# A change to a kernel

A Trainium2 kernel in raw Bass. Each change is traced through the code before it is run; then its result is given, and at the end why.

## The inputs

From the reference program:

~~~python
kernel_name = 'mk_gnn_ffn_d1_gnn_r8_d13a0a'
~~~

The reference program's inputs, by name, type and shape:

~~~text
x: float32 [6250, 256]
src: int32 [206250]
dst: int32 [206250]
edge_type_8: int32 [206250]
node_type_5: int32 [6250]
L0_gnn_basis0: float32 [4, 256, 256]
L0_gnn_comp0: float32 [8, 4]
L0_gnn_root0: float32 [256, 256]
L0_gnn_bias0: float32 [256]
L0_gnn_basis1: float32 [4, 256, 256]
L0_gnn_comp1: float32 [8, 4]
L0_gnn_root1: float32 [256, 256]
L0_gnn_bias1: float32 [256]
L0_gnn_lin_w: float32 [5, 256, 256]
L0_gnn_lin_b: float32 [5, 256]
L0_ffn_gamma: float32 [256]
L0_ffn_beta: float32 [256]
L0_ffn_Wr: float32 [256, 8]
L0_ffn_br: float32 [8]
L0_ffn_W1: float32 [8, 256, 512]
L0_ffn_b1: float32 [8, 512]
L0_ffn_W2: float32 [8, 512, 256]
L0_ffn_b2: float32 [8, 256]
~~~

## The kernel

This version passes the check below. Parts that the changes do not touch are left out, as marked.

~~~python
from contextlib import ExitStack
import itertools
import concourse.bass as bass
from concourse import mybir
ALU = mybir.AluOpType
ACT = mybir.ActivationFunctionType
AX = mybir.AxisListType
F32 = mybir.dt.float32
BF16 = mybir.dt.bfloat16
I32 = mybir.dt.int32
U32 = mybir.dt.uint32
P = 128
N, D, E, R, NBASIS, TYPES = 6250, 256, 206250, 8, 4, 5
EXPERTS, HID = 8, 512
EPS = 1e-5
HALVES = D // P
HCH = HID // P
BD = 64
SLOTS = BD * R
BLOCKS = -(-N // BD)
PAIRS = -(-N // P)
# ... lines 22 to 24 left out
START = 1
RUN = 3
TILES = 18
# ... lines 28 to 32 left out
GROUP = 7
# ... lines 34 to 37 left out
MIXES = R * NBASIS
# ... lines 39 to 46 left out
class Chain:
    def __init__(self, eng, sem):
        self.eng, self.sem, self.base, self.n = eng, sem, 0, 0
    def begin(self, base):
        self.base, self.n = base, 0
    def link(self, ins):
        self.n += 1
        ins.then_inc(self.sem, 1)
        self.eng.wait_ge(self.sem, self.base + self.n)
def build(nc, x, src, dst, etype, ntype, basis0, comp0, root0, bias0, basis1, comp1, root1, bias1,
          lin_w, lin_b, gamma, beta, Wr, br, W1, b1, W2, b2, out):
    with ExitStack() as ctx:
        def sb(name, shape, dt):
            return ctx.enter_context(nc.sbuf_tensor(name, shape, dt))
        def sem(name):
            return ctx.enter_context(nc.semaphore(name))
# ... lines 63 to 67 left out
        idx_d = dram("idx_d", (P, BLOCKS, TILES), I32)
        rel_d = dram("rel_d", (P, BLOCKS, TILES), F32)
# ... lines 70 to 72 left out
        featT = sb("featT", [P, HALVES, NPAD], F32)
        slot = sb("slot", [P, TILES, PARTS * D], BF16)
        basis_sb = sb("basis_sb", [P, NBASIS, HALVES, D], F32)
        mixed = sb("mixed", [P, NBASIS, HALVES, P], F32)
        scaled = sb("scaled", [P, HALVES, R, P], F32)
        ffn_w = sb("ffn_w", [P, HALVES * EXPERTS * HID + EXPERTS * HCH * D], F32)
        w1_sb = ffn_w[:, 0:HALVES * EXPERTS * HID].rearrange("p (e k h) -> p e k h", e=EXPERTS, k=HALVES)
        w2_sb = ffn_w[:, HALVES * EXPERTS * HID:].rearrange("p (e c d) -> p e c d", e=EXPERTS, c=HCH)
        linw_sb = sb("linw_sb", [P, TYPES, HALVES, D], F32)
        root_sb = sb("root_sb", [P, 2, HALVES, D], F32)
        wr_sb = sb("wr_sb", [P, HALVES, EXPERTS], F32)
        small = sb("small", [P, 96], F32)
        bias_sb = [small[:, 0:2], small[:, 2:4]]
        gamma_sb, beta_sb = small[:, 4:6], small[:, 6:8]
# ... lines 87 to 89 left out
        b2_sb = sb("b2_sb", [EXPERTS, D], F32)
        br_sb = sb("br_sb", [1, EXPERTS], F32)
        ident = sb("ident", [P, P], F32)
# ... lines 93 to 95 left out
        iota8 = sb("iota8", [P, EXPERTS], F32)
        pid = sb("pid", [P, 1], F32)
        hot = sb("hot", [P, 2, TILES, COLS], BF16)
        idx = sb("idx", [P, 2, TILES], I32)
        rel = sb("rel", [P, 2, TILES], F32)
        off = sb("off", [1, 2, WORDS], I32)
        inv = sb("inv", [P, 2, SLOTS], F32)
        hcur = sb("hcur", [P, HALVES, P], F32)
# ... lines 104 to 109 left out
        tmaskT = sb("tmaskT", [TYPES, P], F32)
        x1 = sb("x1", [P, D], F32)
        zn = sb("zn", [P, D], F32)
        stats = sb("stats", [P, 6], F32)
        mv = sb("mv", [P, 2], F32)
        rstd = sb("rstd", [P, 1], F32)
# ... lines 116 to 127 stand in the diff
        def carve(t, at, n):
            return t[:, at:at + n]
        GW = GROUP * D
        xg = [carve(ffn_w, i * GW, GW).rearrange("p (t d) -> p t d", t=GROUP) for i in range(2)]
        xn = [carve(ffn_w, (2 + i) * GW, GW).rearrange("p (t d) -> p t d", t=GROUP) for i in range(2)]
        grest = carve(ffn_w, 4 * GW, GW).rearrange("p (t d) -> p t d", t=GROUP)
# ... lines 134 to 148 left out
        idx_all = carve(ffn_w, 5 * GW + PARTS * GW, BLOCKS * TILES).bitcast(I32).rearrange(
            "p (b t) -> p b t", t=TILES)
        rel_all = late[:, 0:BLOCKS * TILES].rearrange("p (b t) -> p b t", t=TILES)
        first = mixed[:, :, :, :].rearrange("p b k n -> p (b k n)")[0:BLOCKS, 0:5 * TILES].rearrange(
            "p (a t) -> p a t", a=5)
        first_i, low_i = first[:, 0, :].bitcast(I32), first[:, 1, :].bitcast(I32)
        base = first[:, 2, :]
        word = first[:, 3, 0:WORDS]
        word_i = first[:, 4, 0:WORDS].bitcast(I32)
# ... lines 158 to 161 left out
        before = x1[:, P:P + BLOCKS]
# ... lines 163 to 181 left out
        in_window = carve(early, 2 * CAP, BLOCKS * TILES).rearrange("p (b t) -> p b t", t=TILES)
# ... lines 183 to 185 left out
        bank = [ctx.enter_context(nc.psum_tensor(f"bank{i}", [P, 512], F32)) for i in range(8)]
        S = bank[0:2]
        T, T2, C = bank[2], bank[3], bank[4]
# ... lines 189 to 191 left out
        LG = T2[:, 384:384 + EXPERTS]
# ... lines 193 to 223 left out
        margin_done = sem("margin_done")
# ... lines 225 to 233 left out
        gathered = [sem(f"gathered{k}") for k in range(TILES)]
        used = {k: sem(f"used{k}") for k in range(RUN - 1, TILES, RUN)}
# ... lines 236 to 242 left out
        root_added = sem("root_added")
# ... lines 244 to 249 left out
        inv_in = [sem(f"inv_in{i}") for i in range(2)]
        node_in = sem("node_in")
        mask_done = sem("mask_done")
        lin_ps = sem("lin_ps")
        lin_acc = sem("lin_acc")
# ... lines 255 to 260 stand in the diff
        wfT_ps = sem("wfT_ps")
        wfT_done = sem("wfT_done")
        h_ps = sem("h_ps")
        h_act = sem("h_act")
        y_ps = sem("y_ps")
        y_acc = sem("y_acc")
# ... lines 267 to 287 left out
        def summed(eng, G, h, back=0):
            eng.wait_ge(used[TILES - 1], G * 2 + (START + h + 1 - back))
# ... lines 290 to 298 left out
        def _(sp):
            sp.sem_inc(y_acc, 2 * START)
            sp.sem_inc(out_done, 16 * START)
            for q in (sc_ready, relu_done, rest_done, b2_added, mid_done, lo_done, znT_done, lin_acc, feat_saved, *used.values()):
                sp.sem_inc(q, START)
            for i, a in enumerate((dst, etype, src)):
                sp.dma_start(raw[:, i, :], a.rearrange("(p c) -> p c", p=EROWS)).then_inc(raw_in[i], 16)
            def load_group(i, g):
                if not isinstance(g, int) or g >= 2:
                    sp.wait_ge(g_norm, g - 1)
                if isinstance(g, int) and g == GROUPS - 1:
                    base = g * GROUP * P
                    sp.dma_start(xg[i][:, 0:GROUP - 1, :], x[base:base + (GROUP - 1) * P, :].rearrange(
                        "(t p) d -> p t d", p=P)).then_inc(xg_in[i], 16)
                    sp.dma_start(xg[i][0:LAST, GROUP - 1, :], x[N - LAST:N, :]).then_inc(xg_in[i], 16)
                else:
                    src_ap = x_g[g] if isinstance(g, int) else x_g[bass.ds(g, 1), :, :, :].rearrange(
# ... lines 316 to 320 left out
            for i, a in enumerate((key_d, src_d)):
# ... lines 322 to 338 left out
            sp.dma_start(wr_sb[:, :, :], Wr.rearrange("(k p) e -> p k e", p=P)).then_inc(weights_in, 16)
# ... lines 340 to 363 left out
            def plain():
                sp.sem_inc(sp_waited, 1)
# ... lines 366 to 392 left out
            def store_inv(p):
                sp.wait_ge(sc_ready, p * 2 + (START + 2))
# ... lines 395 to 426 left out
            def load_inv(h, G, p):
                sp.wait_ge(sc_ready, G * 2 + (START + h - 1))
                sp.dma_start(inv[:, h, :], inv_p[bass.ds(p, 1), h, :].rearrange(
                    "a s -> (a s)").partition_broadcast(P)).then_inc(inv_in[h], 16)
            def load_nodes(p, n=P):
                sp.wait_ge(lin_acc, START + 6 * p)
# ... lines 433 to 448 left out
            sp.wait_ge(out_done, 16 * (START + PAIRS))
        @block.gpsimd
        def _(gp):
            def plain():
                gp.sem_inc(pool_waited, 1)
# ... lines 454 to 467 left out
            gp.memset(ident[:, :], 0.0).then_inc(s_const, 1)
# ... lines 469 to 497 left out
            def general_sums(layer):
# ... lines 499 to 505 left out
                with gp.Fori(0, STEPS) as i:
# ... lines 507 to 515 left out
                    gp.indirect_dma_start(out=sums_d, out_offset=bass.IndirectOffsetOnAxis(ap=g_dest, axis=0),
                                          in_=g_sum, in_offset=None, compute_op=ALU.add).then_inc(added, 16)
# ... lines 518 to 533 left out
        def _(act_):
            sc = nc.scalar
            def norm_group(i, g):
                act_.wait_ge(g_var, g + 1)
                sc.activation(gvar[:, :], gvar[:, :], ACT.Sqrt, bias=eps_col[:, :]).then_inc(g_std, 1)
                act_.wait_ge(g_stat, g + 1)
                if not isinstance(g, int) or g >= 2:
                    act_.wait_ge(g_Tc, g - 1)
                    act_.wait_ge(g_rest, g - 1)
                for t in range(GROUP):
                    last = sc.activation(xn[i][:, t, :], xg[i][:, t, :], ACT.Identity,
                                         bias=gshift[:, i, t:t + 1], scale=grstd[:, i, t:t + 1])
                last.then_inc(g_norm, 1)
                act_.wait_ge(g_norm, g + 1)
                if not isinstance(g, int) or g >= 2:
                    act_.wait_ge(g_out[i], 8 * (g - i))
                sc.activation(gparts[i][:, :, 0, :], xn[i], ACT.Copy).then_inc(g_hi, 1)
                for j in range(4):
                    n = min(4, 2 * GROUP - 4 * j) // 2
                    act_.wait_ge(g_T, g * 4 + j + 1)
                    node = g * (GROUP * P) + j * 2 * P
                    for k in range(HALVES):
                        last = sc.activation(featT[:, k, bass.ds(node, n * P)],
                                             bank[j][:, k * n * P:(k + 1) * n * P], ACT.Copy)
# ... lines 558 to 560 left out
            with act_.Fori(1, (GROUPS - 1) // 2) as g2:
# ... lines 562 to 564 left out
            act_.wait_ge(weights_in, 16 * N_WEIGHTS)
            def relu(layer, G, p):
                if layer == 0:
                    act_.wait_ge(tr_done, G + 1)
                    act_.wait_ge(hT_done, p)
                    act_.wait_ge(feat_saved, START + p)
                else:
                    act_.wait_ge(root_added, p + 1)
                for k in range(HALVES):
                    summed_up = T[:, k * P:(k + 1) * P] if layer == 0 else hcur[:, k, :]
                    last = sc.activation(hcur[:, k, :], summed_up, ACT.Relu,
                                         bias=bias_sb[layer][:, k:k + 1])
                last.then_inc(relu_done, 1)
            def publish(p):
                act_.wait_ge(hT_done, p + 1)
                act_.wait_ge(parts_out, p * 16)
                sc.activation(parts[:, 0, :], T2[:, 0:D], ACT.Copy).then_inc(hi_done, 1)
                act_.wait_ge(rest_done, START + p + 1)
                sc.activation(parts[:, 1, :], rest[:, :], ACT.Copy).then_inc(mid_done, 1)
                act_.wait_ge(lo_done, START + p + 1)
                act_.wait_ge(mid_done, START + p + 1)
                act_.dma_start(tab_p[bass.ds(p, 1), :, :].rearrange("a p d -> (a p) d"),
                               parts[:, :, :].rearrange("p q d -> p (q d)")).then_inc(parts_out, 16)
            relu(0, 0, 0)
            publish(0)
            with act_.Fori(1, PAIRS) as p:
                relu(0, p, p)
                publish(p)
            def gelu(r, e):
                act_.wait_ge(h_ps, r * EXPERTS + e + 1)
                if e >= 2:
                    act_.wait_ge(y_ps, r * EXPERTS + e - 1)
                for c in range(HCH):
                    last = sc.activation(act[:, e % 2, c, :], HP[e % 2][:, c * P:(c + 1) * P], ACT.Gelu,
                                         bias=b1_sb[:, e * HCH + c:e * HCH + c + 1])
                last.then_inc(h_act, 1)
# ... lines 601 to 638 stand in the diff
        def _(dve):
            v = nc.vector
            ch = Chain(dve, s_dve)
            chg = Chain(dve, s_general)
            def plain(at=0):
                v.memset(idle[:, at:at + 1], 0.0)
# ... lines 645 to 647 left out
            v.scalar_tensor_tensor(out=edge_f[0], in0=raw[:, 0, :], scalar=float(R), in1=raw[:, 1, :],
                                   op0=ALU.mult, op1=ALU.add).then_inc(edges_f, 1)
# ... lines 650 to 655 left out
            ch.link(v.tensor_scalar(found[B, 0:1], T[B, 0:1], -1.0, 0.0, ALU.add, ALU.max))
            v.tensor_copy(row_i[B, :], found[B, 0:1]).then_inc(row_ready, 1)
            def group_stats(i, g):
                dve.wait_ge(xg_in[i], 8 * (g - i) + 16 + (16 if isinstance(g, int) and g == GROUPS - 1 else 0))
                if not isinstance(g, int) or g >= 1:
                    dve.wait_ge(g_norm, g)
                plain()
# ... lines 663 to 665 left out
                plain()
# ... lines 667 to 672 left out
                v.scalar_tensor_tensor(out=gshift[:, i, :], in0=gmv[:, :, 0], scalar=-1.0,
                                       in1=grstd[:, i, :], op0=ALU.mult, op1=ALU.mult).then_inc(g_stat, 1)
            def group_parts(i, g):
                dve.wait_ge(g_hi, g + 1)
                if not isinstance(g, int) or g >= 1:
# ... lines 678 to 688 left out
            ch.link(v.tensor_reduce(found[B, 1:2], rows, AX.X, ALU.add))
            ch.link(v.scalar_tensor_tensor(out=found[B, 2:3], in0=found[B, 0:1], scalar=float(ECOLS),
                                           in1=found[B, 1:2], op0=ALU.mult, op1=ALU.add))
# ... lines 692 to 698 left out
            ch.link(v.tensor_tensor(base, first_i, low_i, ALU.subtract))
            ch.link(v.memset(base[:, 0:1], 0.0))
# ... lines 701 to 722 left out
            dve.wait_ge(win_copied, TILES // 2)
# ... lines 724 to 753 left out
            def general_sums(layer):
                dve.wait_ge(below_made, layer + 1)
                with dve.Fori(0, STEPS) as i:
# ... lines 757 to 763 left out
                    v.tensor_reduce(g_tmp[:, 0:1], before_me, AX.X, ALU.add).then_inc(same_ready, 1)
# ... lines 765 to 767 left out
                    v.scalar_tensor_tensor(out=g_dest, in0=g_tmp[:, 2:3], scalar=g_tmp[:, 1:2], in1=spare_row,
                                           op0=ALU.mult, op1=ALU.add).then_inc(dest_ready, 1)
                    dve.wait_ge(edge_sum, n + 1)
                    v.tensor_copy(g_sum, T2[:, 0:MCOLS]).then_inc(edge_sum_out, 1)
                    assert chg.n == 3
            def mix_bases(layer, G, first=0, last_=MIXES):
                if first == 0:
                    if not isinstance(G, int) or G > 0:
                        dve.wait_ge(tr_done, G)
                    dve.wait_ge(sc_ready, G * 2 + (START + 2))
                for j in range(first, last_):
                    r, b = divmod(j, NBASIS)
                    s = comp_sb[layer][:, r * NBASIS + b:r * NBASIS + b + 1]
                    if r == 0:
                        ins = v.tensor_scalar(mixed[:, b, :, :], scaled[:, :, r, :], s, None, ALU.mult)
                    else:
                        ins = v.scalar_tensor_tensor(out=mixed[:, b, :, :], in0=scaled[:, :, r, :],
                                                     scalar=s, in1=mixed[:, b, :, :], op0=ALU.mult, op1=ALU.add)
                    if b == NBASIS - 1 and r < R - 1:
                        ch.link(ins)
                if last_ == MIXES:
                    ins.then_inc(mixed_ready, 1)
            def one_hots(h, G):
                with dve.If(general):
                    pass
                with dve.Else():
                    one_hots_fast(h, G)
            def one_hots_fast(h, G):
                dve.wait_ge(idx_in[h], G * 48 + 48)
                summed(dve, G, h, back=2)
                v.tensor_tensor(hot[:, h, :, :], iota_b[:, :].unsqueeze(1).broadcast_to([P, TILES, COLS]),
                                rel[:, h, :].unsqueeze(2).broadcast_to([P, TILES, COLS]),
                                ALU.is_equal).then_inc(hot_ready, 1)
            def scale(layer, h, G, p):
                summed(dve, G, h)
                iv = inv[:, h, :]
                if layer == 0:
                    dve.wait_ge(inv_out, p * 16)
                    ch.link(v.tensor_scalar(iv, C[:, :], 1.0, None, ALU.max))
                    ch.link(v.reciprocal(iv, iv))
                else:
                    dve.wait_ge(inv_in[h], p * 16 + 16)
                if h == 0:
                    dve.wait_ge(mixed_ready, G)
                for k in range(HALVES):
                    last = v.tensor_tensor(
                        scaled[:, k, :, h * BD:(h + 1) * BD].rearrange("p r n -> p n r"),
                        S[k][:, :].rearrange("p (n r) -> p n r", r=R),
                        iv.rearrange("p (n r) -> p n r", r=R), ALU.mult)
                last.then_inc(sc_ready, 1)
            def save(p):
                dve.wait_ge(root_ps, p + 1)
                v.tensor_copy(featT[:, :, bass.ds(p * P, P)],
                              ROOTED[:, 0:D].rearrange("p (k n) -> p k n", k=HALVES)).then_inc(feat_saved, 1)
                dve.wait_ge(hi_done, p + 1)
                dve.wait_ge(mid_done, START + p)
                dve.wait_ge(lo_done, START + p)
                v.tensor_tensor(rest[:, :], T2[:, 0:D], parts[:, 0, :], ALU.subtract).then_inc(rest_done, 1)
                dve.wait_ge(mid_done, START + p + 1)
                v.tensor_tensor(parts[:, 2, :], rest[:, :], parts[:, 1, :], ALU.subtract).then_inc(lo_done, 1)
            def layer_norm(dst_, src_, count):
                plain()
                ch.link(v.bn_stats(stats[:, :], src_))
                plain()
                v.bn_aggr(mv[:, :], stats[:, :]).then_inc(ln_var, 1)
                dve.wait_ge(ln_std, count)
                ch.link(v.reciprocal(rstd[:, :], std[:, :]))
                return v.tensor_scalar(dst_, src_, mv[:, 0:1], rstd[:, 0:1], ALU.subtract, ALU.mult)
            def add_root(p):
                dve.wait_ge(tr_done, p + (PAIRS + 1))
                v.tensor_tensor(hcur[:, :, :], T[:, 0:D].rearrange("p (k n) -> p k n", k=HALVES),
                                featT[:, :, bass.ds(p * P, P)], ALU.add).then_inc(root_added, 1)
            def masks(p):
                dve.wait_ge(node_in, p * 48 + 48)
                v.tensor_scalar(tmask[:, :], iota8[:, 0:TYPES], ntcol[:, 0:1], None, ALU.is_equal)
                v.tensor_scalar(tmaskT[:, :], ntrow[:, :], pid[0:TYPES, 0:1], None,
                                ALU.is_equal).then_inc(mask_done, 1)
                dve.wait_ge(mask_done, p + 1)
            def typed(q):
                for j in range(TYPES + 1):
                    dve.wait_ge(lin_ps, q * 6 + j + 1)
                    acc = xcur if j == 0 else x1
                    s = tmask[:, j:j + 1] if j < TYPES else 1.0
                    v.scalar_tensor_tensor(out=x1[:, :], in0=YP[j % 2][:, 0:D], scalar=s, in1=acc[:, :],
                                           op0=ALU.mult, op1=ALU.add).then_inc(lin_acc, 1)
                    dve.wait_ge(lin_acc, START + q * 6 + j + 1)
                dve.wait_ge(znT_done, START + q)
                ch.link(layer_norm(zn[:, :], x1[:, :], q * 2 + 1))
                layer_norm(zn[:, :], zn[:, :], q * 2 + 2).then_inc(zn_done, 1)
            def margin(p):
                dve.wait_ge(lg_done, p + 1)
                v.tensor_copy(lg[:, :], LG).then_inc(lg_read, 1)
                dve.wait_ge(lg_read, p + 1)
                plain()
                ch.link(v.max(top[:, :], lg[:, :]))
                plain()
                ch.link(v.max_index(topi[:, :], top[:, :], lg[:, :]))
                v.tensor_copy(topf[:, :], topi[:, 0:2])
                v.tensor_tensor(soft[:, 0:1], top[:, 0:1], top[:, 1:2], ALU.subtract).then_inc(margin_done, 1)
            def route(p):
# ... lines 868 to 877 stand in the diff
                if e == 0:
                    dve.wait_ge(out_done, r * 16 + 16 * START)
                    plain(2)
                acc = x1 if e == 0 else o
                v.scalar_tensor_tensor(out=o[:, :], in0=YP[e % 2][:, 0:D], scalar=wfull[:, 0, e:e + 1],
                                       in1=acc[:, :], op0=ALU.mult, op1=ALU.add).then_inc(y_acc, 1)
                if e < EXPERTS - 1:
                    dve.wait_ge(y_acc, r * EXPERTS + (2 * START + e + 1))
                if e == 6:
                    dve.wait_ge(b2_ps, r + 1)
                    v.tensor_tensor(o[:, :], o[:, :], T[:, 0:D], ALU.add).then_inc(b2_added, 1)
                    dve.wait_ge(b2_added, START + r + 1)
            def first_layer():
                one_hots(0, 0)
                one_hots(1, 0)
                for h in range(2):
                    scale(0, h, 0, 0)
                    if h == 0:
                        one_hots(0, 1)
                mix_bases(0, 0)
                one_hots(1, 1)
                base = ch.base + ch.n
                def body(p, more=True):
                    scale(0, 0, p, p)
                    if more:
                        one_hots(0, p + 1)
                    scale(0, 1, p, p)
                    save(p - 1)
                    mix_bases(0, p)
                    if more:
                        one_hots(1, p + 1)
                per = 4 + (R - 1)
                with dve.Fori(1, PAIRS - 1) as p:
                    ch.begin(p * per + (base - per))
                    body(p)
                    assert ch.n == per, ch.n
                ch.begin(base + per * (PAIRS - 2))
# ... lines 915 to 963 stand in the diff
            with dve.If(general):
                general_sums(0)
            first_layer()
            with dve.If(general):
                general_sums(1)
            second_layer()
        @block.tensor
        def _(pe):
# ... lines 972 to 976 left out
            def turn_group(i, g):
                pe.wait_ge(g_norm, g + 1)
                pe.wait_ge(g_Tc, g)
                for j in range(4):
                    n = min(4, 2 * GROUP - 4 * j) // 2
                    for k in range(HALVES):
                        for a in range(n):
                            last = t.transpose(bank[j][:, (k * n + a) * P:(k * n + a + 1) * P],
                                               xn[i][:, 2 * j + a, k * P:(k + 1) * P], ident[:, :])
# ... lines 986 to 990 left out
            for j in range(TILES // 2):
                if j >= 2:
                    pe.wait_ge(win_copied, j - 1)
                for a in range(2):
                    k = 2 * j + a
                    t.transpose(bank[4 + j % 2][:, a * 256:a * 256 + BLOCKS], win[:, 0, k * P:(k + 1) * P],
                                ident[0:BLOCKS, 0:BLOCKS])
                    last = t.transpose(bank[4 + j % 2][:, a * 256 + P:a * 256 + P + BLOCKS],
                                       win[:, 1, k * P:(k + 1) * P], ident[0:BLOCKS, 0:BLOCKS])
                last.then_inc(win_T, 1)
            pe.wait_ge(win_copied, TILES // 2)
# ... lines 1002 to 1007 left out
            t.matmul(C[0:1, P:P + BLOCKS], has_last, ident[0:BLOCKS, 0:BLOCKS], start=True, stop=True)
# ... lines 1009 to 1013 left out
            def general_sums(layer):
                with pe.Fori(0, STEPS) as i:
                    n = i + layer * STEPS
                    pe.wait_ge(edge_in, n * 32 + 32)
                    t.matmul(T[:, 0:P], g_key.broadcast_to([P, P]), ident[:, :], start=True,
# ... lines 1019 to 1021 left out
                    t.matmul(T2[:, D:MCOLS], same, ones_b[:, 0:1], start=True, stop=True)
                    for q in range(PARTS):
                        last = t.matmul(T2[:, 0:D], same, g_rows[:, q * D:(q + 1) * D], start=(q == 0),
                                        stop=(q == PARTS - 1))
                    last.then_inc(edge_sum, 1)
            def aggregate_general(layer, h, G):
                pe.wait_ge(sc_ready, G * 2 + (START + h))
# ... lines 1029 to 1036 left out
                last.then_inc(used[TILES - 1], 1)
            loads = itertools.count()
            class Block:
                def __init__(self, layer, n, h=None):
# ... lines 1041 to 1045 left out
                    pe.wait_ge(sc_ready, n + START)
                    pe.wait_ge(hot_ready, n + 1)
                    self.full = 16 * n + 16 if static else pe.snap(n * 16 + 16, min_val=16)
                def more(self, count):
                    for k in range(self.k, self.k + count):
                        self.tile(k)
                    self.k += count
                def tile(self, k):
# ... lines 1054 to 1069 left out
                    if self.layer == 0:
                        t.matmul(C[:, at], ones_b[:, :], oh, start=(k == 0), stop=(k == TILES - 1),
                                 skip_group_check=True)
                    for f in range(HALVES):
                        for q in range(PARTS):
                            last = t.matmul(S[f][:, at],
                                            slot[:, k, q * D + f * P:q * D + (f + 1) * P], oh,
                                            start=(k == 0 and q == 0), stop=(k == TILES - 1 and q == PARTS - 1),
# ... lines 1078 to 1080 left out
            class WholeBlock:
                def __init__(self, layer, G, h):
                    self.args, self.done = (layer, h, G), False
                def more(self, count):
                    if not self.done:
                        aggregate_general(*self.args)
                    self.done = True
            def transform(layer, G, p):
                pe.wait_ge(mixed_ready, G + 1)
                if layer == 0:
                    pe.wait_ge(relu_done, START + p)
                elif not isinstance(p, int) or p > 1:
                    pe.wait_ge(b2_added, p)
                for o_ in range(HALVES):
                    n = 0
                    for k in range(HALVES):
                        if layer == 0:
                            t.matmul(T[:, o_ * P:(o_ + 1) * P], root_sb[:, 0, k, o_ * P:(o_ + 1) * P],
                                     featT[:, k, bass.ds(p * P, P)], start=(k == 0), stop=False)
                        for b in range(NBASIS):
                            n += 1
                            last = t.matmul(T[:, o_ * P:(o_ + 1) * P], basis_sb[:, b, k, o_ * P:(o_ + 1) * P],
                                            mixed[:, b, k, :], start=(layer == 1 and n == 1),
                                            stop=(n == NBASIS * HALVES))
                last.then_inc(tr_done, 1)
            def turn(p):
                pe.wait_ge(relu_done, START + p + 1)
                pe.wait_ge(rest_done, START + p)
                for k in range(HALVES):
                    last = t.transpose(T2[:, k * P:(k + 1) * P], hcur[:, k, :], ident[:, :])
                last.then_inc(hT_done, 1)
                pe.wait_ge(feat_saved, START + p)
                for o_ in range(HALVES):
                    for k in range(HALVES):
                        last = t.matmul(ROOTED[:, o_ * P:(o_ + 1) * P], root_sb[:, 1, k, o_ * P:(o_ + 1) * P],
                                        hcur[:, k, :], start=(k == 0), stop=(k == HALVES - 1))
                last.then_inc(root_ps, 1)
            def typed(q, j, r):
                if j == 0:
                    pe.wait_ge(relu_done, START + q + (PAIRS + 1))
                    pe.wait_ge(mask_done, q + 1)
# ... lines 1122 to 1128 stand in the diff
                    last = t.matmul(Y, hcur[:, 1, :], linw_sb[:, j, 1, :], start=False, stop=True)
                else:
                    last = t.matmul(Y, tmaskT[:, :], linb_sb[:, :], start=True, stop=True)
                last.then_inc(lin_ps, 1)
            def turn_normed(q):
                pe.wait_ge(zn_done, q + 1)
                for k in range(HALVES):
# ... lines 1136 to 1146 stand in the diff
                    for k in range(HALVES):
                        last = t.matmul(HP[e % 2][:, c * P:(c + 1) * P], w1_sb[:, e, k, c * P:(c + 1) * P],
                                        xnT[:, k, :], start=(k == 0), stop=(k == HALVES - 1))
                if half == 1:
                    last.then_inc(h_ps, 1)
# ... lines 1152 to 1159 stand in the diff
                    last = t.matmul(YP[e % 2][:, 0:D], act[:, e % 2, c, :], w2_sb[:, e, c, :],
# ... lines 1161 to 1167 stand in the diff
                            up(r, e, half)
                        more(tiles[half])
# ... lines 1170 to 1211 stand in the diff
                general_sums(0)
                for h in range(2):
                    aggregate_general(0, h, 0)
                pe.wait_ge(basis_in[0], 16)
                with pe.Fori(1, PAIRS) as p:
                    aggregate_general(0, 0, p)
                    transform(0, p - 1, p - 1)
                    aggregate_general(0, 1, p)
                    turn(p - 1)
            with pe.Else():
                pe.wait_ge(basis_in[0], 16)
                with pe.Fori(0, BLOCKS) as n:
                    Block(0, n).more(TILES)
                    with pe.If(n > 1):
                        p = ((n >> 1) - 1).with_bounds(min_val=0, max_val=PAIRS - 2)
                        with pe.If((n & 1) == 0):
                            transform(0, p, p)
                        with pe.Else():
                            turn(p)
            transform(0, PAIRS - 1, PAIRS - 1)
            turn(PAIRS - 1)
            def weights_ready():
                pe.wait_ge(basis_in[1], 16)
# ... lines 1235 to 1247 stand in the diff
            with pe.Else():
                second_layer(lambda p, h: Block(1, p * 2 + (BLOCKS + h), h))
            dense(r=PAIRS - 1)
_INS = ['x', 'src', 'dst', 'edge_type_8', 'node_type_5', 'L0_gnn_basis0', 'L0_gnn_comp0', 'L0_gnn_root0',
        'L0_gnn_bias0', 'L0_gnn_basis1', 'L0_gnn_comp1', 'L0_gnn_root1', 'L0_gnn_bias1', 'L0_gnn_lin_w',
# ... lines 1253 to 1269 left out
~~~

## The check

Each version is built for the chip and then run in the instruction-level simulator with its race detector on. The run must end, and the outputs must be finite and agree with the reference within bounds. A version can fail by a data race, a semaphore race, a deadlock, NaN or inf, wrong values, a read of memory that it has not written, or a refusal by the build. The simulator fills memory that was never written with NaN and refuses most reads of bytes that still belong to an earlier tile.

## Change 1, to the kernel above

~~~diff
--- before.py
+++ after.py
@@ -116,12 +116,13 @@
         idle = sb("idle", [P, 4], F32)
         std = sb("std", [P, 1], F32)
         xnT = sb("xnT", [P, HALVES, P], F32)
+        xnext = sb("xnext", [P, HALVES, P], F32)
         lg = sb("lg", [P, EXPERTS], F32)
         top = sb("top", [P, 8], F32)
         topi = sb("topi", [P, 8], U32)
         topf = sb("topf", [P, 2], F32)
         soft = sb("soft", [P, 4], F32)
-        wfull = sb("wfull", [P, 2, EXPERTS], F32)
+        wfull = sb("wfull", [P, 3, EXPERTS], F32)
         wfT = sb("wfT", [EXPERTS, P], F32)
         act = sb("act", [P, 2, HCH, P], F32)
         o = sb("o", [P, D], F32)
@@ -255,6 +256,7 @@
         zn_done = sem("zn_done")
         znT_done = sem("znT_done")
         xnT_done = sem("xnT_done")
+        xnext_done = sem("xnext_done")
         lg_done = sem("lg_done")
         lg_read = sem("lg_read")
         wf_done = sem("wf_done")
@@ -601,38 +603,47 @@
             def deviation(q, i):
                 act_.wait_ge(ln_var, q * 2 + i + 1)
                 sc.activation(std[:, :], mv[:, 1:2], ACT.Sqrt, bias=eps_col[:, :]).then_inc(ln_std, 1)
-            def dense(q=None, r=None, n=P):
+            def dense(a=None, r=None, n=P):
                 if r is not None:
-                    act_.wait_ge(margin_done, r + 1)
+                    gelu(r, 0)
+                    gelu(r, 1)
+                if a is not None:
+                    relu(1, a + PAIRS, a)
+                if r is not None:
+                    gelu(r, 2)
+                if a is not None:
+                    deviation(a, 0)
+                    deviation(a, 1)
+                if r is not None:
+                    gelu(r, 3)
+                if a is not None:
+                    act_.wait_ge(znT_done, START + a + 1)
+                    if not isinstance(a, int) or a > 0:
+                        act_.wait_ge(lg_done, a)
+                    for k in range(HALVES):
+                        last = sc.activation(xnext[:, k, :], T2[:, k * P:(k + 1) * P], ACT.Identity,
+                                             bias=beta_sb[:, k:k + 1], scale=gamma_sb[:, k:k + 1])
+                    last.then_inc(xnext_done, 1)
+                if r is not None:
+                    gelu(r, 4)
+                if a is not None:
+                    act_.wait_ge(margin_done, a + 1)
                     sc.activation(soft[:, 1:2], soft[:, 0:1], ACT.Tanh, scale=0.5).then_inc(tanh_done, 1)
-                    for e in range(4):
-                        gelu(r, e)
+                if r is not None:
+                    gelu(r, 5)
+                    gelu(r, 6)
                     act_.wait_ge(wfT_ps, r + 1)
                     sc.activation(wfT[:, :], T2[0:EXPERTS, 256:256 + P], ACT.Copy).then_inc(wfT_done, 1)
-                    for e in range(4, 6):
-                        gelu(r, e)
-                if q is not None:
-                    relu(1, q + PAIRS, q)
-                if r is not None:
-                    gelu(r, 6)
-                if q is not None:
-                    deviation(q, 0)
-                if r is not None:
                     gelu(r, 7)
-                if q is not None:
-                    deviation(q, 1)
-                    act_.wait_ge(znT_done, START + q + 1)
-                    for k in range(HALVES):
-                        last = sc.activation(xnT[:, k, :], T2[:, k * P:(k + 1) * P], ACT.Identity,
-                                             bias=beta_sb[:, k:k + 1], scale=gamma_sb[:, k:k + 1])
-                    last.then_inc(xnT_done, 1)
+                if a is not None:
+                    act_.wait_ge(xnext_done, a + 1)
+                    sc.activation(xnT[:, :, :], xnext[:, :, :], ACT.Copy).then_inc(xnT_done, 1)
                 if r is not None:
                     act_.wait_ge(y_acc, 2 * START + (r + 1) * EXPERTS)
                     act_.dma_start(out[bass.ds(r * P, n), :], o[0:n, :]).then_inc(out_done, 16)
-            dense(q=0)
-            with act_.Fori(2, PAIRS) as p:
-                dense(q=p - 1, r=p - 2)
-            dense(q=PAIRS - 1, r=PAIRS - 2)
+            dense(a=0)
+            with act_.Fori(2, PAIRS + 1) as p:
+                dense(a=p - 1, r=p - 2)
             dense(r=PAIRS - 1, n=LAST)
             act_.wait_ge(out_done, 16 * (START + PAIRS))
         @block.vector
@@ -868,10 +879,11 @@
                 dve.wait_ge(tanh_done, p + 1)
                 v.tensor_scalar(soft[:, 2:3], soft[:, 1:2], 0.5, 0.5, ALU.mult, ALU.add)
                 ch.link(v.tensor_scalar(soft[:, 3:4], soft[:, 1:2], -0.5, 0.5, ALU.mult, ALU.add))
-                v.tensor_scalar(wfull[:, 0, :], iota8[:, :], topf[:, 0:1], soft[:, 2:3], ALU.is_equal, ALU.mult)
+                v.tensor_scalar(wfull[:, 2, :], iota8[:, :], topf[:, 0:1], soft[:, 2:3], ALU.is_equal, ALU.mult)
                 ch.link(v.tensor_scalar(wfull[:, 1, :], iota8[:, :], topf[:, 1:2], soft[:, 3:4],
                                         ALU.is_equal, ALU.mult))
-                v.tensor_tensor(wfull[:, 0, :], wfull[:, 0, :], wfull[:, 1, :], ALU.add).then_inc(wf_done, 1)
+            def take_weights(p):
+                v.tensor_tensor(wfull[:, 0, :], wfull[:, 2, :], wfull[:, 1, :], ALU.add).then_inc(wf_done, 1)
                 dve.wait_ge(wf_done, p + 1)
             def expert(r, e):
                 dve.wait_ge(y_ps, r * EXPERTS + e + 1)
@@ -915,49 +927,60 @@
                 body(PAIRS - 1, more=False)
                 save(PAIRS - 1)
             def second_layer():
-                def body(q=None, r=None, p=None):
-                    if p is not None:
+                def body(a=None, r=None, y=None, x=None):
+                    if x is not None:
                         plain(1)
-                        one_hots(0, p + PAIRS)
+                        one_hots(0, x + PAIRS)
+                    if a is not None:
+                        add_root(a)
+                        masks(a)
                     if r is not None:
-                        margin(r)
-                    if p is not None:
-                        plain(3)
-                        one_hots(1, p + PAIRS)
+                        expert(r, 0)
+                        expert(r, 1)
+                    if a is not None:
+                        typed(a)
                     if r is not None:
-                        route(r)
-                    for e, (first, last_) in enumerate(((0, 12), (12, 20), (20, 28), (28, MIXES))):
-                        if q is not None:
-                            mix_bases(1, q + PAIRS, first, last_)
+                        expert(r, 2)
+                    if y is not None:
+                        scale(1, 1, y + PAIRS, y)
+                        mix_bases(1, y + PAIRS, 0, 4)
+                    if a is not None:
+                        margin(a)
+                    if y is not None:
+                        mix_bases(1, y + PAIRS, 4, 8)
+                    if r is not None:
+                        expert(r, 3)
+                    if a is not None:
+                        route(a)
+                    for e, (first, last_) in ((4, (8, 16)), (5, (16, 24)), (6, (24, MIXES))):
+                        if y is not None:
+                            mix_bases(1, y + PAIRS, first, last_)
                         if r is not None:
                             expert(r, e)
-                    if p is not None:
-                        scale(1, 0, p + PAIRS, p)
-                    if r is not None:
-                        expert(r, 4)
-                    if q is not None:
-                        add_root(q)
-                        masks(q)
-                    if r is not None:
-                        expert(r, 5)
-                    if q is not None:
-                        typed(q)
-                    if r is not None:
-                        expert(r, 6)
-                    if p is not None:
-                        scale(1, 1, p + PAIRS, p)
+                    if x is not None:
+                        plain(3)
+                        one_hots(1, x + PAIRS)
+                        scale(1, 0, x + PAIRS, x)
                     if r is not None:
                         expert(r, 7)
-                body(p=0)
-                body(q=0, p=1)
+                    if a is not None:
+                        take_weights(a)
+                plain(1)
+                one_hots(0, PAIRS)
+                plain(3)
+                one_hots(1, PAIRS)
+                scale(1, 0, PAIRS, 0)
+                body(y=0, x=1)
+                body(a=0, y=1, x=2)
                 base = ch.base + ch.n
                 per = 5 + 4 + (R - 1)
-                with dve.Fori(2, PAIRS) as p:
+                with dve.Fori(2, PAIRS - 1) as p:
                     ch.begin(p * per + (base - 2 * per))
-                    body(q=p - 1, r=p - 2, p=p)
+                    body(a=p - 1, r=p - 2, y=p, x=p + 1)
                     assert ch.n == per, ch.n
-                ch.begin(base + per * (PAIRS - 2))
-                body(q=PAIRS - 1, r=PAIRS - 2)
+                ch.begin(base + per * (PAIRS - 3))
+                body(a=PAIRS - 2, r=PAIRS - 3, y=PAIRS - 1)
+                body(a=PAIRS - 1, r=PAIRS - 2)
                 body(r=PAIRS - 1)
             dve.wait_ge(weights_in, 16 * N_WEIGHTS)
             dve.wait_ge(tables_out, 48)
@@ -1122,7 +1145,7 @@
                 if j >= 2:
                     pe.wait_ge(lin_acc, START + q * 6 + (j - 1))
                 elif r is not None:
-                    pe.wait_ge(y_acc, r * EXPERTS + (2 * START + 5 + j))
+                    pe.wait_ge(y_acc, r * EXPERTS + (2 * START + 1 + j))
                 Y = YP[j % 2][:, 0:D]
                 if j < TYPES:
                     t.matmul(Y, hcur[:, 0, :], linw_sb[:, j, 0, :], start=True, stop=False)
@@ -1136,11 +1159,15 @@
                     last = t.transpose(T2[:, k * P:(k + 1) * P], zn[:, k * P:(k + 1) * P], ident[:, :])
                 last.then_inc(znT_done, 1)
             def logits(q):
-                pe.wait_ge(xnT_done, q + 1)
+                pe.wait_ge(xnext_done, q + 1)
+                if not isinstance(q, int) or q > 0:
+                    pe.wait_ge(lg_read, q)
                 for k in range(HALVES):
-                    t.matmul(LG, xnT[:, k, :], wr_sb[:, k, :], start=(k == 0), stop=False)
+                    t.matmul(LG, xnext[:, k, :], wr_sb[:, k, :], start=(k == 0), stop=False)
                 t.matmul(LG, ones_f[0:1, :], br_sb[:, :], start=False, stop=True).then_inc(lg_done, 1)
             def up(r, e, half):
+                if half == 0 and e == 0:
+                    pe.wait_ge(xnT_done, r + 1)
                 if half == 0 and e >= 2:
                     pe.wait_ge(h_act, r * EXPERTS + (e - 1))
                 for c in range(half * 2, half * 2 + 2):
@@ -1152,8 +1179,8 @@
             def down(r, e, half, q):
                 if half == 0:
                     pe.wait_ge(h_act, r * EXPERTS + (e + 1))
-                    if e >= 6 and q is not None:
-                        pe.wait_ge(lin_acc, START + q * 6 + (e - 1))
+                    if e in (2, 3) and q is not None:
+                        pe.wait_ge(lin_acc, START + q * 6 + (e + 3))
                     else:
                         pe.wait_ge(y_acc, r * EXPERTS + (2 * START + e - 1))
                 for c in range(half * 2, half * 2 + 2):
@@ -1161,7 +1188,7 @@
                                     start=(c == 0), stop=(c == HCH - 1))
                 if half == 1:
                     last.then_inc(y_ps, 1)
-            def dense(block_of=None, q=None, r=None):
+            def dense(block_of=None, a=None, r=None, y=None, x=None):
                 def ups(e, tiles=(0, 0)):
                     for half in range(2):
                         if r is not None:
@@ -1170,42 +1197,47 @@
                 def downs(e, tiles=(0, 0)):
                     for half in range(2):
                         if r is not None:
-                            down(r, e, half, q)
+                            down(r, e, half, a)
                         more(tiles[half])
-                def open_block(h):
-                    return block_of(h).more if block_of is not None else lambda count: None
+                def open_block(p, h):
+                    return block_of(p, h).more if p is not None else lambda count: None
                 more = lambda count: None
                 ups(0)
-                more = open_block(0)
-                for e in range(1, 5):
-                    ups(e, (1, 1))
-                    if e == 4 and r is not None:
-                        pe.wait_ge(wf_done, r + 1)
-                        t.transpose(T2[0:EXPERTS, 256:256 + P], wfull[:, 0, :], ident[:, :]).then_inc(wfT_ps, 1)
-                    downs(e - 1, (1, 1))
-                ups(5, (1, 1))
-                downs(4)
-                if q is not None:
-                    transform(1, q + PAIRS, q)
-                more = open_block(1)
-                ups(6, (2, 2))
-                downs(5, (2, 2))
+                more = open_block(y, 1)
+                ups(1, (1, 2))
+                if a is not None:
+                    transform(1, a + PAIRS, a)
+                downs(0, (1, 1))
+                ups(2, (1, 1))
+                downs(1, (1, 1))
                 for j in range(TYPES + 1):
-                    if q is not None:
-                        typed(q, j, r)
+                    if a is not None:
+                        typed(a, j, r)
                     if j < TYPES:
                         more(1)
+                ups(3, (1, 1))
+                downs(2, (1, 1))
+                ups(4)
+                if a is not None:
+                    turn_normed(a)
+                downs(3)
+                if a is not None:
+                    logits(a)
+                more = open_block(x, 0)
+                ups(5, (1, 2))
+                downs(4, (1, 2))
+                ups(6, (1, 2))
+                if r is not None:
+                    pe.wait_ge(wf_done, r + 1)
+                    t.transpose(T2[0:EXPERTS, 256:256 + P], wfull[:, 0, :], ident[:, :]).then_inc(wfT_ps, 1)
+                downs(5, (1, 2))
                 ups(7, (1, 1))
                 if r is not None:
                     pe.wait_ge(wfT_done, r + 1)
-                    pe.wait_ge(root_added, PAIRS if q is None else q + 1)
+                    pe.wait_ge(root_added, PAIRS if a is None else a + 1)
                     t.matmul(T[:, 0:D], wfT[:, :], b2_sb[:, :], start=True, stop=True).then_inc(b2_ps, 1)
-                downs(6, (2, 1))
-                if q is not None:
-                    turn_normed(q)
-                downs(7)
-                if q is not None:
-                    logits(q)
+                downs(6, (1, 1))
+                downs(7, (1, 1))
             pe.wait_ge(g_Tc, GROUPS)
             pe.wait_ge(weights_in, 16 * N_WEIGHTS)
             with pe.If(general):
@@ -1235,13 +1267,14 @@
                 pe.wait_ge(ffn_in, 16 * (2 * EXPERTS + 1))
                 pe.wait_ge(feat_saved, START + PAIRS)
             def second_layer(block_of):
-                for h in range(2):
-                    block_of(0, h).more(TILES)
+                block_of(0, 0).more(TILES)
                 weights_ready()
-                dense(lambda h: block_of(1, h), q=0)
-                with pe.Fori(2, PAIRS) as p:
-                    dense(lambda h: block_of(p, h), q=p - 1, r=p - 2)
-                dense(q=PAIRS - 1, r=PAIRS - 2)
+                dense(block_of, y=0, x=1)
+                dense(block_of, a=0, y=1, x=2)
+                with pe.Fori(2, PAIRS - 1) as p:
+                    dense(block_of, a=p - 1, r=p - 2, y=p, x=p + 1)
+                dense(block_of, a=PAIRS - 2, r=PAIRS - 3, y=PAIRS - 1)
+                dense(a=PAIRS - 1, r=PAIRS - 2)
             with pe.If(general):
                 general_sums(1)
                 second_layer(lambda p, h: WholeBlock(1, p + PAIRS, h))
~~~

### Trace

1. Hunks in order.
- Buffers: adds `xnext` (1,024 bytes per partition) and a third plane of `wfull` (32 bytes more).
- Semaphore `xnext_done` is added.
- ACT `dense`: new order of gelu, relu, deviation, xnext, tanh, wfT and xnT copy. The loop becomes `Fori(2, PAIRS + 1)`.
- DVE `route` writes `wfull[:, 2, :]`; `take_weights` makes `wfull[:, 0, :]`.
- DVE `second_layer` has stages a, r, y, x, loop `Fori(2, PAIRS - 1)`.
- PE `typed` waits y_acc +1+j; `logits` reads `xnext`; `up` waits xnT_done; `down` waits lin_acc for e 2 and 3.
- PE `dense`: blocks (y,1) and (x,0), moved transform, typed, turn_normed, logits and T2 transpose. `second_layer` has new prologue and epilogue.

2. Space. Printed large tensors: slot 27,648, ffn_w 65,536, basis 8,192, scaled 8,192, linw 10,240, mixed 4,096, root 4,096, inv 4,096, act 4,096. featT depends on the unseen NPAD, about 50 KB, and COLS is unseen, so no total can be formed. Growth is 1,056 bytes. This remains a small risk.

3. Trip counts, with PAIRS = 49. DVE: body(y=0,x=1); body(a=0,y=1,x=2); p=2..47 gives a=1..46, r=0..45, y=2..47, x=3..48; then a=47,r=46,y=48; a=48,r=47; r=48. PE has the same list. ACT: a=0; p=2..49 gives a=1..48, r=0..47; then r=48. All stages run 49 times on each engine, and the short store `n=LAST` falls on r=48.

4. Chain counts. typed links 5, margin 2, route 2, mix 7: 16 = `5 + 4 + (R - 1)`. Splitting mix at 4, 8, 16, 24 keeps every link at b == 3. After 46 trips `base + per * (PAIRS - 3)` is base + 46·16. The count agrees.

5. Tiles. Block (y,1): ups1 3, downs0 2, ups2 2, downs1 2, typed 5, ups3 2, downs2 2 = 18. Block (x,0): ups5 3, downs4 3, ups6 3, downs5 3, ups7 2, downs6 2, downs7 2 = 18. Both blocks are whole.

6. YP reuse. Initial y_acc is 2. typed j=0 waits 8r+3, which is expert 0 read; j=1 waits 8r+4, expert 1 read. down(2) waits lin_acc 1+6a+5, so typed j=4 left YP[0]; down(3) waits +6, so j=5 left YP[1]. down(4) waits 8r+5, expert 2 done. down(0) waits 8r+1, the previous expert 6. On DVE, `expert(r, 0)` and `expert(r, 1)` stand before `typed(a)`, which matches, and x1 is read by expert 0 before typed(a) overwrites it.

7. xnT and HP. Could ACT overwrite xnT while PE reads it? The copy follows gelu(r,7), which waits h_ps 8r+8, the last up. up(r+1,0) waits `xnT_done, r + 1` in its own numbering, so gelus 6 and 7 have also left HP[0] and HP[1]. gelu(r,0) writes act[0] after h_ps 8r+1; the matmul behind it follows down(r-1,6) on PE, whose matmuls complete in order. These places hold.

8. xnext. Its write waits lg_done a, so the logits of a-1 have read it; logits(a) waits xnext_done a+1. The copy to xnT waits `xnext_done, a + 1` on ACT itself. LG rewrite waits lg_read a. SBUF to SBUF Copy over [P,2,128] is legal on ScalarE.

9. wfull. route(a) writes planes 2 and 1; take_weights(a) follows expert(r,7), so plane 0 still holds r's weights for all eight experts. PE's transpose of plane 0 precedes b2_ps, which DVE awaits in expert 6 before take_weights. The first r=0 reads what take_weights(0) wrote in body(a=0).

10. Deadlock walk, middle trip p=10 (a=9, r=8, y=10, x=11). PE up(8,0) needs xnT_done 9, given in ACT's preceding trip. Block (10,1) needs scale(1,0,10), done in DVE's preceding body. transform(9) needs the mix of 9, preceding body, and b2_added 9 = START + 8, through r=7. DVE add_root(9) then runs, ACT relu after gelu 0 and 1. PE typed needs experts 0 and 1, whose downs stand earlier. DVE add_root(9) has run by then, so gelu 2 precedes the deviations, so down(2) is fed; gelu 3 follows them and needs up(3), which is after typed. turn_normed needs zn_done, which needs the deviations. DVE scale(1,1,10) needs block (10,1), ended in downs(2). Block (11,0) waits that scale. gelu 4 precedes the margin wait, and margin needs logits, already issued. gelu 6, then wfT_ps: the transpose stands before downs(5), and needs gelu 4 only. gelu 7 needs y_ps 8r+6, from downs(5). b2 needs wfT_done and root_added 10. down(7) needs expert 5. scale(1,0,11) before expert 7 needs block (11,0), whose last tile waits on no DVE step after it. No cycle among these three engines.

11. SP feed. DVE now wants idx_in for x = p+1 before typed(p-1). `load_nodes(p)` waits lin_acc `START + 6 * p`, which is typed(p-1) finished. If SP issued load_nodes(p) before the index load for p+1, both would stop. The second-layer SP order is left out, so this cannot be settled. It is the main hidden risk. load_inv(0,x) waits only scale(1,0,x-1), and load_inv(1,y) only scale(1,1,y-1), both earlier.

12. T bank and mixes. mix_bases(y) waits tr_done y+PAIRS, given by transform(a) earlier in the same dense. scale(1,0,x) overwrites `scaled` after the whole mix of y, DVE order plus `dve.wait_ge(mixed_ready, G)`. T is rewritten by b2 after root_added a+1.

13. Bank T2. Formerly the weight transpose into `T2[0:EXPERTS, 256:256 + P]` waited for wf_done, which followed the LG read. Now wf_done r+1 comes from the previous body, while margin(a) reads LG in the same bank. Does anything else order them? Before the transpose PE passes y_acc of expert 2, sc_ready of scale(1,1,y), and h_act of gelu 4; margin follows the first two on DVE by one quarter of the mix start. So no semaphore orders it. The PSUM page of the Trainium skill makes a same bank and quadrant overlap in time a collision, even on disjoint bytes. The bytes are disjoint: 256..383 against 384..391.

14. Timing for step 13. After scale(1,1,y), DVE has four [128,256] mix operations and then the small copy, about 2 µs. PE after that same scale must run nine tiles of block (x,0), each six matmuls, plus ups 5, downs 4, ups 6. That is many times longer. The windows do not meet in practice, though the gap is not guarded. ACT's read of wfT follows its margin wait, so it does not meet the LG read.

15. Weighing. Every semaphore number traced agrees and no byte is exposed. The riskiest new access is the T2 transpose beside the LG read, separated only by the long PE work; next is the unseen SP order. A pass is the more likely forecast, with a deadlock through SP or a bank conflict as the alternatives.

Verdict before the run: it passes the check (chance of passing: 68 in 100).

### Result

The version failed with a data race.

~~~text
PsumBankConflict: PSUM bank conflict (core 0): PE WRITE(bank3) and the earlier DVE READ(bank3) both use PSUM bank 3, partitions 0-31, and nothing orders them: the earlier instruction is DVE instruction #2616 and engine PE is only synchronized with DVE instructions through #2611.
Prior Instruction I-2704 : DVE TensorCopy wait:S[lg_done]>=R[DVE_DVE_second_layer_fori_2542_i_snap_2545] out=[dt.float32@lg_set:[[8, 128], [1, 8]]] in=[dt.float32@bank3_set+384:[[512, 128], [1, 8]]]  update:S[lg_read]++1
Current Instruction I-6884 :  PE Matmult wait:S[wf_done]>=R[PE_tmp_6250] out=[dt.float32@bank3_set+256:[[512, 8], [1, 128]]] in=[dt.float32@ident_set:[[128, 128], [1, 128]], dt.float32@wfull_set:[[24, 128], [1, 8]]] start_tensor_calc=True stop_tensor_calc=True is_transpose=True tile_size=(128, 32) tile_position=(0, 0)  update:S[wfT_ps]++1
~~~

## Trying a fix

Step 13 found it: PE I-6884, the transpose into bank3 from +256, waits only wf_done; DVE I-2704 copies LG at +384 and raises lg_read. PE is synchronized through #2611, short of #2616. The transpose must wait for margin(a), thus lg_read a + 1.

~~~diff
--- before.py
+++ after.py
@@ -1230,4 +1230,6 @@
                 if r is not None:
                     pe.wait_ge(wf_done, r + 1)
+                    if a is not None:
+                        pe.wait_ge(lg_read, a + 1)
                     t.transpose(T2[0:EXPERTS, 256:256 + P], wfull[:, 0, :], ident[:, :]).then_inc(wfT_ps, 1)
                 downs(5, (1, 2))
~~~

The wait puts the transpose after the LG read of margin(a). It should not block: margin(a) needs expert 2, block (y, 1) and logits(a), all issued by PE before. With a None, wf_done already follows the last margin. No bytes or chain counts change. The left-out SP order stays a risk, though DVE passed one_hots for x and typed(a) in the reported trip. A hidden later fault is the main doubt. Chance of passing: 84 in 100.

The patched version failed with a data race.

~~~text
RaceCondition: Single-core race (core 0)
WRITE(wfull) without proper synchronization with prior op READ(wfull) which is DVE instruction #2664, but this WRITE is only synchronized with DVE instructions through #2659.
Prior Instruction I-2834 : DVE TensorScalarPtr wait:S[y_ps]>=R[DVE_tmp_2776] out=[dt.float32@o_set:[[256, 128], [1, 256]]] in=[dt.float32@bank7_set:[[512, 128], [1, 256]], dt.float32@wfull_set+7:[[24, 128], [1, 1]], dt.float32@o_set:[[256, 128], [1, 256]]] op0=AluOpType.mult reverse0=False op1=AluOpType.add reverse1=False apply_transpose=False is_tensor_scalar_addr=False is_scalar_tensor_tensor=True is_tensor_tensor_scan=False negate_second_output=False  update:S[y_acc]++1
[cut]
~~~

### A second try, on top of the first

The bank conflict is gone and a race it hid shows: the first try's cause was right. DVE I-2834 is #2664 and reads `wfull_set+7`, plane 0 of expert 7, for `o`. The write is covered only through #2659. The message is cut before naming the writer; the code gives `take_weights(a)`, which change 1 put directly after `expert(r, 7)`. `expert` waits on its own y_acc only while `e < EXPERTS - 1`, so expert 7 has no wait behind it, and step 9 relied on program order alone. Before, `route` wrote plane 0 behind later waits and links. The repair needs y_acc to show all experts through round p - 1: 2 * START + p * EXPERTS. In `take_weights` it guards this write and no other instruction. For p = 0 the initial value 2 meets it.

~~~diff
--- before.py
+++ after.py
@@ -884,4 +884,5 @@
                                         ALU.is_equal, ALU.mult))
             def take_weights(p):
+                dve.wait_ge(y_acc, 2 * START + p * EXPERTS)
                 v.tensor_tensor(wfull[:, 0, :], wfull[:, 2, :], wfull[:, 1, :], ALU.add).then_inc(wf_done, 1)
                 dve.wait_ge(wf_done, p + 1)
~~~

With a = r + 1 the count is 2 + 8(r + 1), exactly what expert 7 of round r leaves, so the plane 0 read is complete before the write. DVE waits on its own issued work, so no cycle arises, and chain counts stay. Planes 1 and 2 are guarded by wf_done, and xnext reuse by xnT_done through h_ps. Later trips, the epilogue and the left-out SP order remain the risk. Chance of passing: 83 in 100.

The patched version passed the check.

The run confirms both hunks: the first removed the bank conflict, the second the race on plane 0 of `wfull`. It was not run on a chip. The patch cures both and keeps the change's stages, giving up only the transpose's freedom to run before the `LG` copy, and expert 7's missing wait. "Guards this write and no other instruction" is too narrow: DVE's later instructions stand behind the wait as well.

## Why change 1 failed

The deciding rule is in the PSUM page of the Trainium skill and in the first message: two engines on one bank and quadrant need an order, even on disjoint bytes. Before the change `margin(r)` preceded `route(r)`, whose last instruction raised `wf_done`, so one wait covered the read of `LG` too. On a chip an overlap raises `PSUM_COLLISION` and corrupts data, but in the loop of the fast path nine tiles of PE work stand between the wait for `scale(1, 1, y)` and the transpose. Whether the two accesses meet on a chip was not tried, so harm is unclear.

The second fault falls under the check's race rule, as the second message shows: a compute write over bytes that an earlier compute instruction reads needs that read's completion covered, even when both run on DVE. Program order alone did not satisfy it. The runs show that the check asks for this wait; they do not show that a chip would overwrite the weight before expert 7 has read it.

The trace in hindsight. Step 13 found the exact pair and wrote "no semaphore orders it". Step 14 then dismissed it: "The windows do not meet in practice, though the gap is not guarded." It let an estimate of time overlap decide, while the detector reports accesses of two engines to one bank and quadrant when "nothing orders them". Step 15 ranked a pass above a finding that was already complete.

Step 9 missed the second fault. It took the place of `take_weights(a)` after `expert(r,7)` as enough, and did not ask which wait covers that expert's read of plane 0. Step 15's "no byte is exposed" fell with it.

Step 13's "one quarter of the mix" is also wrong. `mix_bases(1, y + PAIRS, 0, 4)` is 4 of 32 instructions, one eighth. Step 11's worry about a deadlock through SP did not come true: the patched version passed the check.

To carry over. When a pipeline change moves a semaphore's increment to an earlier stage, list what its waiters relied on it to cover, including reads of other columns of the same PSUM bank and quadrant. An estimate of elapsed time does not stand in for a wait. When the change also moves a write up behind a compute reader on the same engine, find the wait or explicit drain that covers that read; program order alone does not pass the check.
